# Expert phase, tensor engine: router matmuls split into per-tile pieces placed between the shared-expert matmuls, with the rank and count matmuls moved to the next step

A Trainium2 kernel in raw Bass, reviewed for correctness before it was run.

## The reference

~~~python
import numpy as np
import jax
import jax.numpy as jnp
def _softmax(x, axis=-1):
    return jax.nn.softmax(x, axis=axis)
def _gelu(x):
    return jax.nn.gelu(x, approximate=True)
def _silu(x):
    return jax.nn.silu(x)
def _sigmoid(x):
    return jax.nn.sigmoid(x)
def _layernorm(x, axis=-1, eps=1e-05):
    m = jnp.mean(x, axis=axis, keepdims=True)
    v = jnp.var(x, axis=axis, keepdims=True)
    return (x - m) / jnp.sqrt(v + eps)
def _scatter_add(tgt, idx, src, axis=0):
    return tgt.at[idx].add(src)
def _segment_sum(src, seg, n):
    return jax.ops.segment_sum(src, seg, n)
kernel_name = 'mk_xattn_ffn_d1_seqx_r4_bf0003'
def setup_inputs(seed: int=0):
    np.random.seed(seed)
    _w = jnp.asarray
    def _rec_inputs():
        import jax
        import jax.numpy as jnp
        _rk = jax.random.key(seed)
        x = 7.22e-05 + 1 * jax.random.normal(jax.random.fold_in(_rk, 1), (32, 112, 256), jnp.float32)
        _lenS = 112 - jax.random.randint(jax.random.fold_in(_rk, 7), (32,), 0, max(1, 112 // 4) + 1, jnp.int32)
        _lenS2 = 375 - jax.random.randint(jax.random.fold_in(_rk, 8), (32,), 0, max(1, 375 // 4) + 1, jnp.int32)
        _ctx_768P = jax.random.normal(jax.random.fold_in(_rk, 11), (32, 16, 192), jnp.float32)
        _ctx_768c = jax.random.dirichlet(jax.random.fold_in(_rk, 511), 0.3 * jnp.ones((16,), jnp.float32), (32, 375))
        _ctx_768t = jnp.einsum('bsk,bkd->bsd', _ctx_768c, _ctx_768P)
        _ctx_768t = _ctx_768t * jax.lax.rsqrt(jnp.mean(jnp.square(_ctx_768t)) + 1e-12) * 0.953939
        ctx_768 = 2.09791e-05 + 1.00001 * (_ctx_768t + 0.3 * jax.random.normal(jax.random.fold_in(_rk, 611), (32, 375, 192), jnp.float32))
        return (x, ctx_768)
    x, ctx_768 = _rec_inputs()
    def _L0_xattn_setup():
        import jax, jax.numpy as jnp
        import numpy as np
        HEADS = 8
        DIM_HEAD = 64
        SCALE = DIM_HEAD ** (-0.5)
        key = jax.random.key(seed)
        ks = jax.random.split(key, 7)
        b, n, m = (4, 512, 256)
        qd, cd, inner = (256, 192, HEADS * DIM_HEAD)
        s = lambda fan_in: 1.0 / np.sqrt(fan_in)
        return {'x': jax.random.normal(ks[0], (b, n, qd), jnp.float32), 'context': jax.random.normal(ks[1], (b, m, cd), jnp.float32), 'Wq': jax.random.normal(ks[2], (qd, inner), jnp.float32) * s(qd), 'Wk': jax.random.normal(ks[3], (cd, inner), jnp.float32) * s(cd), 'Wv': jax.random.normal(ks[4], (cd, inner), jnp.float32) * s(cd), 'Wout': jax.random.normal(ks[5], (inner, qd), jnp.float32) * s(inner), 'bout': jax.random.normal(ks[6], (qd,), jnp.float32) * 0.01}
    _L0_xattn_all = _L0_xattn_setup()
    _L0_xattn_in = {k: v for k, v in _L0_xattn_all.items() if k in ('Wq', 'Wk', 'Wv', 'Wout', 'bout')}
    del _L0_xattn_all
    def _L0_ffn_setup():
        import jax, jax.numpy as jnp
        import numpy as np
        B, S, D = (2, 512, 256)
        H = 512
        E = 8
        K = 2
        HS = 512 * 1
        SCALE = 1.0 / float(np.sqrt(D))
        key = jax.random.key(seed)
        ks = jax.random.split(key, 9)
        init = 0.02
        return {'x': jax.random.normal(ks[0], (B, S, D), dtype=jnp.float32), 'Wr': jax.random.normal(ks[1], (D, E), dtype=jnp.float32) * init, 'rb': jnp.zeros((E,), dtype=jnp.float32), 'W1': jax.random.normal(ks[2], (E, D, H), dtype=jnp.float32) * init, 'W2': jax.random.normal(ks[3], (E, H, D), dtype=jnp.float32) * init, 'W3': jax.random.normal(ks[4], (E, D, H), dtype=jnp.float32) * init, 'Ws1': jax.random.normal(ks[5], (D, HS), dtype=jnp.float32) * init, 'Ws2': jax.random.normal(ks[6], (HS, D), dtype=jnp.float32) * init, 'Ws3': jax.random.normal(ks[7], (D, HS), dtype=jnp.float32) * init}
    _L0_ffn_all = _L0_ffn_setup()
    _L0_ffn_in = {k: v for k, v in _L0_ffn_all.items() if k in ('Wr', 'rb', 'W1', 'W2', 'W3', 'Ws1', 'Ws2', 'Ws3')}
    del _L0_ffn_all
    return {'x': x, 'ctx_768': ctx_768, 'L0_xattn_Wq': _L0_xattn_in['Wq'], 'L0_xattn_Wk': _L0_xattn_in['Wk'], 'L0_xattn_Wv': _L0_xattn_in['Wv'], 'L0_xattn_Wout': _L0_xattn_in['Wout'], 'L0_xattn_bout': _L0_xattn_in['bout'], 'L0_ffn_Wr': _L0_ffn_in['Wr'], 'L0_ffn_rb': _L0_ffn_in['rb'], 'L0_ffn_W1': _L0_ffn_in['W1'], 'L0_ffn_W2': _L0_ffn_in['W2'], 'L0_ffn_W3': _L0_ffn_in['W3'], 'L0_ffn_Ws1': _L0_ffn_in['Ws1'], 'L0_ffn_Ws2': _L0_ffn_in['Ws2'], 'L0_ffn_Ws3': _L0_ffn_in['Ws3']}
def reference(x, ctx_768, L0_xattn_Wq, L0_xattn_Wk, L0_xattn_Wv, L0_xattn_Wout, L0_xattn_bout, L0_ffn_Wr, L0_ffn_rb, L0_ffn_W1, L0_ffn_W2, L0_ffn_W3, L0_ffn_Ws1, L0_ffn_Ws2, L0_ffn_Ws3):
    import jax
    import jax.numpy as jnp
    def _L0_xattn_ref(x, context, Wq, Wk, Wv, Wout, bout):
        import jax, jax.numpy as jnp
        import numpy as np
        HEADS = 8
        DIM_HEAD = 64
        SCALE = DIM_HEAD ** (-0.5)
        b, n, _ = x.shape
        m = context.shape[1]
        q = (x @ Wq).reshape(b, n, HEADS, DIM_HEAD)
        k = (context @ Wk).reshape(b, m, HEADS, DIM_HEAD)
        v = (context @ Wv).reshape(b, m, HEADS, DIM_HEAD)
        sim = jnp.einsum('bihd,bjhd->bhij', q, k) * SCALE
        attn = jax.nn.softmax(sim, axis=-1)
        out = jnp.einsum('bhij,bjhd->bihd', attn, v).reshape(b, n, HEADS * DIM_HEAD)
        return out @ Wout + bout
    def _L0_ffn_ref(x, Wr, rb, W1, W2, W3, Ws1, Ws2, Ws3):
        import jax, jax.numpy as jnp
        import numpy as np
        B, S, D = (2, 512, 256)
        H = 512
        E = 8
        K = 2
        HS = 512 * 1
        SCALE = 1.0 / float(np.sqrt(D))
        logits = jnp.einsum('bsd,de->bse', x, Wr) * SCALE
        _, idx = jax.lax.top_k(logits + rb, K)
        gathered = jnp.take_along_axis(logits, idx, axis=-1)
        w = jax.nn.softmax(gathered, axis=-1)
        w_full = jnp.sum(jax.nn.one_hot(idx, E, dtype=x.dtype) * w[..., None], axis=-2)
        h = jnp.einsum('bsd,edh->bseh', x, W1) * jax.nn.silu(jnp.einsum('bsd,edh->bseh', x, W3))
        expert_out = jnp.einsum('bseh,ehd->bsed', h, W2)
        out = jnp.einsum('bsed,bse->bsd', expert_out, w_full)
        hs = jnp.einsum('bsd,dh->bsh', x, Ws1) * jax.nn.silu(jnp.einsum('bsd,dh->bsh', x, Ws3))
        out = out + jnp.einsum('bsh,hd->bsd', hs, Ws2)
        return out
    x = x + _L0_xattn_ref(_layernorm(x, axis=-1), ctx_768, L0_xattn_Wq, L0_xattn_Wk, L0_xattn_Wv, L0_xattn_Wout, L0_xattn_bout)
    x = x + _L0_ffn_ref(_layernorm(x, axis=-1), L0_ffn_Wr, L0_ffn_rb, L0_ffn_W1, L0_ffn_W2, L0_ffn_W3, L0_ffn_Ws1, L0_ffn_Ws2, L0_ffn_Ws3)
    return x
_drawn_inputs = setup_inputs
def setup_inputs(seed=0):
    import zlib
    import numpy as np
    out = dict(_drawn_inputs(seed))
    spreads = {'L0_ffn_rb': (0.0, 0.472)}
    factors = {'L0_xattn_bout': 6.182,
     'L0_ffn_Wr': 8.0,
     'L0_ffn_W1': 3.823,
     'L0_ffn_W2': 3.824,
     'L0_ffn_W3': 3.868,
     'L0_ffn_Ws1': 2.677,
     'L0_ffn_Ws3': 2.714}
    for name, (base, spread) in spreads.items():
        noise = np.random.default_rng([zlib.crc32(name.encode()), seed]).standard_normal(out[name].shape)
        drawn = base * np.exp(spread * noise) if base else spread * noise
        out[name] = jnp.asarray(drawn.astype(out[name].dtype))
    for name, factor in factors.items():
        out[name] = (out[name] * factor).astype(out[name].dtype)
    return out
~~~

## The kernel before

This version passed the check below.

Parts that the change does not touch are left out, as marked.

~~~python
from contextlib import ExitStack
import concourse.bass as bass
from concourse import mybir
F32 = mybir.dt.float32
F32R = mybir.dt.float32r
U32 = mybir.dt.uint32
ALU = mybir.AluOpType
ACT = mybir.ActivationFunctionType
AX = mybir.AxisListType
EPS = 1e-5
def wait(eng, sem, count):
    if not isinstance(count, int) or count > 0:
        eng.wait_ge(sem, count)
UNIT_BANKS = 3
PROLOGUE = ["c00", "c10", "k00", "k10", "k20", "k30", "v00", "xt0", "xt1", "v10", "q0", "c01", "c11"]
UNITS = ["v20", "k01", "k21", "q1", "k11", "c00", "v01", "v11", "w1", "xt0", "c10", "v21", "k31", "xt1", "k20",
         "k00", "k10", "k30", "v00", "q0", "w0", "v10", "c01", "c11"]
LAST_UNITS = ["q1", "v20", "k31", "k01", "k11", "v21", "v11", "v01", "k21", "t0", "t1", "w1", "g0", "g1", "u1",
              "u0", "h1", "h0", "r", "y0", "y1", "w0", "z1"]
def names_of(p, last):
    if last:
        return LAST_UNITS
# ... lines 23 to 32 left out
ALL = "xckqvtwrzguhy"
HI = "xckqvtgh"
DONE = "xckqtwrzuhy"
# ... lines 36 to 63 left out
def build(nc, x, ctx, Wq, Wk, Wv, Wout, bout, Wr, rb, W1, W2, W3, Ws1, Ws2, Ws3, out):
    B, N, D = x.shape
    _, M, C = ctx.shape
    INNER = Wq.shape[1]
    HEADS, DH = 8, INNER // 8
    E, _, H = W1.shape
    TOKENS = B * N
    KR = 125
    KT = M // KR
    ME = M + 1
    CT = C - 128
    PAIRS = B // 2
    N2 = 2 * N
    assert KT * KR == M and CT == 64 and DH == 64 and D == 256 and B % 2 == 0
    QSCALE = DH ** -0.5
    RSCALE = D ** -0.5
    TILES = TOKENS // 128
    CHUNK = 512
    CHUNKS = TOKENS // CHUNK
    TC = CHUNK // 128
    MH = H // 128
    PIECES = 6
    DONE_TILES = 2
# ... lines 87 to 89 left out
    x1_dram = nc.dram_tensor("x1_scratch", (TOKENS, D), F32, kind="Internal").ap()
    HALVES = 2 * E
    wsplit = nc.dram_tensor("w_split_scratch", (HALVES, PIECES, 128, 512), F32, kind="Internal").ap()
    ROW, CAP = 272, TOKENS + 128
    xs_dram = nc.dram_tensor("x_sorted_scratch", (E * CAP, ROW), F32, kind="Internal").ap()
    top = ExitStack()
    sb = lambda name, shape, dt=F32, at=top: at.enter_context(nc.sbuf_tensor(name, shape, dt))
    sem = lambda name: top.enter_context(nc.semaphore(name))
    with top:
# ... lines 99 to 114 left out
        banks = [top.enter_context(nc.psum_tensor(f"banks{i}", [128, 2, 512], F32)) for i in range(4)]
# ... lines 116 to 131 left out
def attention(nc, g):
# ... lines 133 to 146 left out
    sb = lambda name, shape, dt=F32: own.enter_context(nc.sbuf_tensor(name, shape, dt))
    sem = lambda name: own.enter_context(nc.semaphore(name))
    with own:
# ... lines 150 to 179 left out
        S_BANKS, PT_BANKS, O_BANK, U_BANK = banks[0], banks[1], bank[4], bank[5:8]
# ... lines 181 to 208 left out
        AW = [("k", 0), ("k", 1), ("v", 0), ("v", 1), ("q", 0), ("q", 1), ("o", 0), ("o", 1)]
        AW_LOADS = {"k": 48, "v": 48, "q": 32, "o": 16}
        W_HI = {"q": wq_hi, "k": wk_hi, "v": wv_hi, "o": wo_hi}
        W_LO = {"q": wq_lo, "k": wk_lo, "v": wv_lo, "o": wo_lo}
# ... lines 213 to 251 left out
        def _(sp):
# ... lines 253 to 277 left out
            sp.dma_start(x_in[:], x_rows(2, 2)).then_inc(x_loaded, 16)
            sp.wait_ge(unit_made, PROLOGUE.index("c10") + 1)
            load_ctx(2, 0)
            sp.wait_ge(unit_made, PROLOGUE.index("c11") + 1)
            load_ctx(3, 1)
            sp.wait_ge(aw_hi, len(AW))
# ... lines 284 to 473 left out
        def _(act):
            def split_hi(n):
                kind, i = AW[n]
                act.wait_ge(aw_in[kind], AW_LOADS[kind])
                act.activation(piece(W_HI[kind], kind, i), staged(n, kind), ACT.Copy,
                               scale=QSCALE if kind == "q" else 1.0).then_inc(aw_hi, 1)
            def unit(n_made, name, b, ps, n_v=None, at_v=None):
                act.wait_ge(unit_made, n_made)
                if name[0] == "x":
# ... lines 483 to 541 left out
            def body(p):
# ... lines 543 to 617 left out
                if isinstance(p, int) and p == 0:
# ... lines 619 to 622 left out
                    act.wait_ge(router_in, 32)
                    act.activation(wr_split[:, :, 0:E], wr[:], ACT.Copy).then_inc(wr_hi_ready, 1)
            rounds(act, body)
            p = PAIRS - 1
# ... lines 627 to 694 left out
        def _(dve):
# ... lines 696 to 719 left out
            def unit(n_hi, name, b, ps):
                dve.wait_ge(unit_hi, n_hi)
                if name[0] == "x":
                    cols = slice(int(name[2]) * N, (int(name[2]) + 1) * N)
                    dve.tensor_tensor(xT_lo[:, :, cols], ps[:, 0:2 * N].rearrange("p (k n) -> p k n", k=2),
                                      xT_hi[:, :, cols].bitcast(F32), ALU.subtract).then_inc(unit_done, 1)
                elif name[0] == "t":
                    dve.tensor_tensor(firstT_lo[:, int(name[1]), :], ps[:], firstT_hi[:, int(name[1]), :].bitcast(F32),
# ... lines 728 to 831 left out
            def low_of_router():
                dve.wait_ge(wr_hi_ready, 1)
                dve.tensor_tensor(wr_split[:, :, E:], wr[:], wr_split[:, :, 0:E].bitcast(F32), ALU.subtract).then_inc(wr_ready, 1)
            def body(p):
                first = isinstance(p, int) and p == 0
# ... lines 837 to 991 left out
        def _(pe):
# ... lines 993 to 996 left out
            def unit(name, b, ps, before):
                if before:
                    pe.wait_ge(unit_done if before[0] else unit_hi, before[1])
                if name[0] == "x":
                    j = int(name[2])
# ... lines 1002 to 1048 left out
            for n, name in enumerate(PROLOGUE):
# ... lines 1050 to 1059 left out
                if name == "q0":
                    pe.wait_ge(aw_lo["q"], 2)
                    pe.wait_ge(unit_done, prologue_count(PROLOGUE.index("xt1") + 1, DONE))
                before = None
                if n >= UNIT_BANKS:
# ... lines 1065 to 1067 left out
            def shared_down(p, t):
                name = f"y{t}"
                before = bank_before(p, True, name)
                pe.wait_ge(unit_done if before[0] else unit_hi, before[1])
                pe.wait_ge(unit_hi, split_count(p, True, f"h{t}"))
                ps = U_BANK[bank_of(p, True, name)][:, 0:D]
# ... lines 1074 to 1111 left out
            def scores(p, last, s):
# ... lines 1113 to 1115 left out
                if s == 2:
                    pe.wait_ge(unit_done, done_count(p, last, "q1"))
                pe.wait_ge(unit_done, done_count(p, last, f"k{m}1") if i else made_before(p, f"k{m}0"))
                wait(pe, exp_ready, 16 * p + 2 * s)
                for n, (q, k) in enumerate(((q_hi, k_hi), (q_lo, k_hi), (q_hi, k_lo))):
# ... lines 1121 to 1250 left out
def experts(nc, g):
# ... lines 1252 to 1255 left out
    (stats, mean_var, var_eps, rstd, minus_half, firstT_hi, firstT_lo) = (
        g[k] for k in "stats2 mean_var2 var_eps2 rstd2 minus_half2 firstT_hi firstT_lo".split())
    (D, E, H, TILES, CHUNK, CHUNKS, TC, MH, PIECES, RSCALE) = (
        g[k] for k in "D E H TILES CHUNK CHUNKS TC MH PIECES RSCALE".split())
    (stage, w_hi1, w_lo1, ident, bank) = (g[k] for k in "stage w_hi1 w_lo1 ident bank".split())
    BLOCK = 128
    BLOCKS = (2 * TOKENS - 1) // BLOCK + E
    SHARED_FIRST = TILES - DONE_TILES
    STEPS = [("S", t) for t in range(DONE_TILES, TILES)] + [("R", j) for j in range(BLOCKS)]
    LAST = len(STEPS)
    RANK_STEPS = [3 * c + 1 for c in range(CHUNKS)]
    SLOT = PIECES * 1024
    AHEAD = 4
    SCATTER_STEPS = {3: 1, 6: 2}
    ROUND = 12582912.0
    own = ExitStack()
    sb = lambda name, shape, dt=F32: own.enter_context(nc.sbuf_tensor(name, shape, dt))
    sem = lambda name: own.enter_context(nc.semaphore(name))
    with own:
# ... lines 1275 to 1278 left out
        XT_BUF = [0, 1, 0, 2, 1, 0, 2]
        xT_hi = [([firstT_hi] + moreT_hi)[b] for b in XT_BUF]
        xT_lo = [([firstT_lo] + moreT_lo)[b] for b in XT_BUF]
        hT_hi = [sb(f"hT_hi{i}", [128, MH, BLOCK], F32R) for i in range(2)]
        hT_lo = [sb(f"hT_lo{i}", [128, MH, BLOCK], F32R) for i in range(2)]
# ... lines 1284 to 1289 left out
        FREE = TC * 2 * ROW
# ... lines 1291 to 1303 left out
        both_sum = sb("both_sum", [128, E])
        seen = sb("seen", [128, CHUNKS + 1, E], F32R)
        at = sb("at", [128, TC, E])
        picked = sb("picked", [128, 2, TC, E])
# ... lines 1308 to 1332 left out
        to_row, share = sb("to_row", [128, BLOCKS], U32), sb("share", [128, BLOCKS])
        A3, A1, HT, YB, XB = bank[0:2], bank[2:4], bank[4], bank[5], bank[6:8]
        x1_loaded = [sem(f"x1_loaded{c}") for c in range(CHUNKS)]
        consts, seen_zero, upper_zero, ones_ready = sem("consts"), sem("seen_zero"), sem("upper_zero"), sem("ones_ready")
        stats_done, var_ready, var_eps_ready, rstd_only, nbias_half, rstd_ready, xn_ready = (
            sem(n + "2") for n in "stats_done var_ready var_eps_ready rstd_only nbias_half rstd_ready xn_ready".split())
        xT_made, xT_hi_ready, xT_ready = sem("xT_made"), sem("xT_hi_ready"), sem("xT_ready")
        logits_made, logits_ready = sem("logits_made"), sem("logits_ready")
        route = sem("route")
        both_ready, ranks_made, ranks_read, slots_ready = (
# ... lines 1343 to 1347 left out
        z_stored = sem("z_stored")
        a3_made, a1_made, sil_ready, hid_ready = sem("a3_made"), sem("a1_made"), sem("sil_ready"), sem("hid_ready")
        t_made, h_hi_ready, h_ready = sem("t_made"), sem("h_hi_ready"), sem("h_ready")
        y_made, y_added, y_copied = sem("y_made"), sem("y_added"), sem("y_copied")
# ... lines 1352 to 1356 left out
        PAIR = 2 * BLOCK
        shT_hi, shT_lo = ([t[:].rearrange("p m n -> p (m n)").rearrange("p (m n) -> p m n", m=2) for t in ts]
                          for ts in (hT_hi, hT_lo))
        YS = [HT[:, 0:D], YB[:, 0:D]]
        def pair_of(u):
            t = DONE_TILES + 2 * (u // 2)
            return t // TC, slice((t % TC) * BLOCK, (t % TC) * BLOCK + PAIR)
        def shared_done(g):
            return sum(kind == "S" for kind, _ in STEPS[:g])
# ... lines 1366 to 1371 left out
        def _(sp):
            x1_rows = x1_dram.rearrange("(t p) d -> p t d", p=128)
            for c in [2, 0, 1] + list(range(3, CHUNKS)):
                if c == CHUNKS - 1:
                    for i in range(2):
                        sp.wait_ge(x1_stored[i], 16 * (PAIRS + i))
                ts = slice(max(c * TC, DONE_TILES), (c + 1) * TC)
                sp.dma_start(acc[:, ts, :], x1_rows[:, ts, :]).then_inc(x1_loaded[c], 16)
            def fill(e):
                for k in range(2):
                    cols = slice((e % 3) * SLOT + k * SLOT // 2, (e % 3) * SLOT + (k + 1) * SLOT // 2)
                    sp.dma_start(ring[:, cols].bitcast(F32).rearrange("p (m n) -> p m n", m=PIECES),
                                 wsplit[2 * e + k].rearrange("m p n -> p m n")).then_inc(ring_in, 16)
            def store_z(c):
                ts = slice(max(c * TC, DONE_TILES), (c + 1) * TC)
                sp.wait_ge(y_added, TC * (c + 1) - DONE_TILES)
                sp.dma_start(z_rows[:, ts, :], acc[:, ts, :]).then_inc(z_stored, 16)
# ... lines 1389 to 1402 left out
            for i in range(3):
                sp.wait_ge(scattered[i], 16 * 2 * TC * ((CHUNKS + 2 - i) // 3))
            for j in range(AHEAD):
                row = sp.value_load(from_row[0:1, j:j + 1], min_val=0, max_val=E * CAP - BLOCK)
                sp.dma_start(xg[j][:], xs_dram[bass.ds(row, BLOCK), :]).then_inc(xg_in[j], 16)
            for c in range(5, CHUNKS):
                store_z(c)
            sp.wait_ge(z_stored, 16 * CHUNKS)
            for e in range(2, E):
                sp.wait_ge(ring_in, 32 * e)
# ... lines 1413 to 1418 left out
        def _(pool):
            def rstd_of(c):
# ... lines 1421 to 1428 left out
                pool.wait_ge(nbias_half, c)
                pool.tensor_scalar(nbias[:], nbias[:], -1.0, None, ALU.mult).then_inc(rstd_ready, 1)
            rstd_of(1)
            pool.iota(iota_e[:], pattern=[[1, E]], base=0, channel_multiplier=0,
# ... lines 1433 to 1460 left out
            def scatter_rows(c):
                pool.wait_ge(ids_ready, c + 1)
                if c:
                    pool.wait_ge(xn_ready, TC * c)
                else:
                    pool.wait_ge(rows_copied, TC)
                pool.wait_ge(shares_ready, c + 1)
                pool.wait_ge(slots_ready, c + 1)
                for i in range(2):
                    for t in range(TC):
                        n = i * TC + t
                        if n in SCATTER_STEPS:
                            pool.wait_ge(hid_ready, RANK_STEPS[c] + SCATTER_STEPS[n] + 1)
                        pool.indirect_dma_start(
                            out=xs_dram[:, :], out_offset=bass.IndirectOffsetOnAxis(
                                ap=slot_u[:, i, c * TC + t:c * TC + t + 1], axis=0),
                            in_=rows[c % 3][:, t, i, :], in_offset=None).then_inc(scattered[c % 3], 16)
            def scatter_y(j):
                if 1 <= j < 3:
# ... lines 1480 to 1486 left out
                if j == 0:
                    pool.wait_ge(z_stored, 16 * CHUNKS)
                pool.wait_ge(y_copied, j + 1)
                pool.indirect_dma_start(
                    out=outf[:, :], out_offset=bass.IndirectOffsetOnAxis(ap=to_row[:, j:j + 1], axis=0),
                    in_=y_sb[j % 4], in_offset=None, bounds_check=TOKENS - 1, oob_is_err=False,
                    compute_op=ALU.add).then_inc(y_out[j % 2], 16)
            ids(0)
# ... lines 1495 to 1498 left out
            def exp_of(c):
                pool.wait_ge(chosen_ready, c + 1)
                pool.tensor_tensor(chosen_e[:], euler[:], chosen[:], ALU.pow).then_inc(chosen_exp, 1)
            for c in range(CHUNKS):
                exp_of(c)
                if c + 2 < CHUNKS:
                    rstd_of(c + 2)
                scatter_rows(c)
                if c + 2 < CHUNKS:
                    ids(c + 2)
            pool.wait_ge(plan_ready, 1)
# ... lines 1510 to 1512 left out
        def _(act):
            def silu(g):
                act.wait_ge(a3_made, g + 1)
                wait(act, hid_ready, g - 1)
                act.activation(sil[g % 2], A3[g % 2][:], ACT.Silu).then_inc(sil_ready, 1)
            def hi_of_hidden(g):
                if g < SHARED_FIRST:
# ... lines 1520 to 1533 left out
            def hi_of_block(j):
                act.wait_ge(xr_made, j + 1)
                if j >= 2:
                    act.wait_ge(a1_made, step_of(j - 2) + 1)
                act.activation(xr_hi[j % 2][:], XB[j % 2][:, 0:2 * BLOCK].rearrange("p (k n) -> p k n", k=2),
                               ACT.Copy).then_inc(xr_hi_ready, 1)
            def gather(j):
# ... lines 1541 to 1548 left out
            def normed(c):
# ... lines 1550 to 1554 left out
                for t in range(TC):
                    x1_rows = acc[:, c * TC + t, :] if c > 1 else x1_second[:, t, :]
                    src = x1_rows.rearrange("p (o d) -> p o d", o=1).to_broadcast([128, 2, D])
                    act.activation(rows[c % 3][:, t, :, 0:D], src, ACT.Identity, bias=nbias[:, t:t + 1],
                                   scale=rstd[:, t:t + 1]).then_inc(xn_ready, 1)
            def hi_of_x(c):
                for k in range(2):
                    act.wait_ge(xT_made, 2 * (c - 1) + k + 1)
                    if c >= 2 and k == 0:
                        before = max([b for b in range(c) if XT_BUF[b] == XT_BUF[c]], default=None)
                        if before is not None:
                            act.wait_ge(a1_made, TC * (before + 1) - DONE_TILES)
                    act.activation(xT_hi[c][:, k, :], XB[k][:], ACT.Copy).then_inc(xT_hi_ready, 1)
            normed(1)
            for g in range(LAST + 2):
                if g >= 2 and STEPS[g - 2][0] == "R":
                    copy_y(g - 2)
                if 1 <= g <= SHARED_FIRST:
# ... lines 1573 to 1584 left out
                if g < SHARED_FIRST:
                    c, at_step = (g + 3) // 3, (g + 1) % 3
                    if at_step == 0 and c + 1 < CHUNKS:
                        normed(c + 1)
                    if at_step == 1 and 1 <= c < CHUNKS:
                        hi_of_x(c)
        @block.vector
        def _(dve):
# ... lines 1593 to 1603 left out
            def lo_of_x(c):
                for k in range(2):
                    dve.wait_ge(xT_hi_ready, 2 * (c - 1) + k + 1)
                    dve.tensor_tensor(xT_lo[c][:, k, :], XB[k][:], xT_hi[c][:, k, :].bitcast(F32),
                                      ALU.subtract).then_inc(xT_ready, 1)
            def linked(instruction):
                instruction.then_inc(route, 1)
                links[0] += 1
                dve.wait_ge(route, links[0])
            def take_picks(c):
                ts = slice(c * TC, (c + 1) * TC)
                wait(dve, logits_made, c)
                src = (XB[0] if c > 0 else first_logits)[:, 0:TC * 2 * E].rearrange("p (t e) -> p t e", e=2 * E)
                linked(dve.tensor_scalar(part[:], src[:, :, E:], RSCALE, None, ALU.mult))
                dve.scalar_tensor_tensor(logits[:, ts, :], src[:, :, 0:E], RSCALE, part[:],
                                         ALU.mult, ALU.add).then_inc(logits_ready, 1)
# ... lines 1620 to 1639 left out
            def take_slots(c):
                ts = slice(c * TC, (c + 1) * TC)
                dve.wait_ge(chosen_exp, c + 1)
                linked(dve.tensor_tensor(total[:], chosen_e[:, 0, :], chosen_e[:, 1, :], ALU.add))
# ... lines 1644 to 1649 left out
                dve.wait_ge(ranks_made, c + 1)
                dve.tensor_tensor(at[:], XB[1][:, 0:TC * E].rearrange("p (t e) -> p t e", t=TC),
                                  base_e[:].rearrange("p (o e) -> p o e", o=1).to_broadcast([128, TC, E]),
                                  ALU.add).then_inc(ranks_read, 1)
# ... lines 1654 to 1659 left out
            def plan_experts():
                dve.wait_ge(counts_made, 1)
                linked(dve.tensor_copy(count[:], XB[0][:, 0:E]))
                dve.tensor_tensor(row_end[:], count[:], base_e[:], ALU.add).then_inc(ends_ready, 1)
                linked(dve.tensor_scalar(blocks_f[:], count[:], 1.0 / BLOCK, 0.498, ALU.mult, ALU.add))
                linked(dve.tensor_scalar(blocks_f[:], blocks_f[:], ROUND, None, ALU.add))
                linked(dve.tensor_scalar(blocks_f[:], blocks_f[:], -ROUND, 1.0, ALU.add, ALU.max))
                linked(dve.tensor_tensor_scan(blocks_up[:, 1:E + 1], ones_e[:], blocks_f[:], 0.0, ALU.mult, ALU.add))
# ... lines 1668 to 1687 left out
            def plan_rows():
                dve.tensor_scalar(last_row[:], blocks_f[:, E - 1:E], float(BLOCK), float((E - 1) * CAP - BLOCK),
                                  ALU.mult, ALU.add)
                dve.tensor_scalar(ring_at[:], of_block[:, 0, :], float(SLOT), None, ALU.mult)
                dve.tensor_scalar(ring_need[:], expert1[:], 32.0, None, ALU.mult)
                dve.tensor_scalar(ring_free[:], blocks_up[:], float(SHARED_FIRST), None, ALU.add)
                dve.tensor_tensor(within[:], iota_j[:], of_block[:, 1, :], ALU.subtract)
                linked(dve.tensor_scalar(first_row[:], expert1[:], float(CAP), -float(CAP), ALU.mult, ALU.add))
                dve.scalar_tensor_tensor(row_f[:], within[:], float(BLOCK), first_row[:], ALU.mult, ALU.add)
                linked(dve.scalar_tensor_tensor(left[:], within[:], -float(BLOCK), of_block[:, 2, :], ALU.mult, ALU.add))
                dve.tensor_scalar(from_row[:], row_f[:], last_row[:, 0:1], None, ALU.min)
                linked(dve.scalar_tensor_tensor(must_f[:, 1:BLOCKS], within[:, 1:BLOCKS], 0.0, earlier[:, 0:BLOCKS - 1],
                                                ALU.is_le, ALU.add))
                dve.tensor_scalar(must_land[:, 1:BLOCKS], must_f[:, 1:BLOCKS], 16.0, None, ALU.mult)
                dve.scalar_tensor_tensor(outside[:], left[:], iota_p[:, 0:1], dump[:, 0:BLOCKS], ALU.is_le,
                                         ALU.mult).then_inc(plan_ready, 1)
            def take_chosen(c):
                ts = slice(c * TC, (c + 1) * TC)
                linked(dve.tensor_tensor(picked[:], pick[:, :, ts, :],
                                         logits[:, ts, :].rearrange("p (o t) e -> p o t e", o=1).to_broadcast([128, 2, TC, E]),
# ... lines 1708 to 1713 left out
            def hidden(g):
                dve.wait_ge(sil_ready, g + 1)
                dve.wait_ge(a1_made, g + 1)
                wait(dve, h_ready, g - 1)
                wait(dve, t_made, routed_done(max(g - 1, 0)))
                dve.tensor_tensor(hid[g % 2][:], A1[g % 2][:], sil[g % 2], ALU.mult).then_inc(hid_ready, 1)
            def lo_of_hidden(g):
                dve.wait_ge(h_hi_ready, g + 1)
# ... lines 1722 to 1728 left out
            def lo_of_block(j):
                dve.wait_ge(xr_hi_ready, j + 1)
                dve.tensor_tensor(xr_lo[j % 2][:], XB[j % 2][:, 0:2 * BLOCK].rearrange("p (k n) -> p k n", k=2),
                                  xr_hi[j % 2][:].bitcast(F32), ALU.subtract).then_inc(xr_ready, 1)
            def rows_of_block(j):
# ... lines 1734 to 1743 left out
            dve.wait_ge(seen_zero, 1)
            take_picks(0)
            for g in range(LAST + 2):
                if g % 2 and 3 <= g <= SHARED_FIRST + 1:
                    add_y(g - 3)
                    add_y(g - 2)
                if 1 <= g <= LAST:
                    lo_of_hidden(g - 1)
                if g < LAST:
                    hidden(g)
                j = g + 2 - SHARED_FIRST
                if 0 <= j < BLOCKS:
                    lo_of_block(j)
                    rows_of_block(j)
                if g < SHARED_FIRST:
                    c, at_step = (g + 3) // 3, (g + 1) % 3
                    if at_step == 0:
                        if c < CHUNKS:
                            take_picks(c)
                    elif at_step == 1:
                        if c < CHUNKS:
                            lo_of_x(c)
                        if 0 <= c - 1 < CHUNKS:
                            take_chosen(c - 1)
                    elif c + 1 < CHUNKS:
                        statistics(c + 1)
                    if g in RANK_STEPS:
                        take_slots(RANK_STEPS.index(g))
                    if g == RANK_STEPS[-1] + 1:
                        plan_experts()
                    if g == RANK_STEPS[-1] + 2:
                        plan_blocks()
                    if g == RANK_STEPS[-1] + 3:
                        plan_sums()
                        plan_rows()
        @block.tensor
        def _(pe):
            ring_off = {}
            def six(o, xs, ws):
                for k in range(2):
                    (hi, lo), (whi, wlo) = xs[k], ws[k]
                    pe.matmul(o, hi, whi, start=(k == 0), stop=False)
                    pe.matmul(o, hi, wlo, start=False, stop=False)
                    mm = pe.matmul(o, lo, whi, start=False, stop=(k == 1))
                return mm
            def up_shared(o, u, first):
                c, at = pair_of(u)
                for mm in range(2):
                    for k in range(2):
                        base = 1024 - 1024 * first + k * H + (2 * (u % 2) + mm) * 128
                        whi, wlo = w_hi1[:, base:base + 128], w_lo1[:, base:base + 128]
                        ps = o[:, mm * PAIR:(mm + 1) * PAIR]
                        pe.matmul(ps, whi, xT_hi[c][:, k, at], start=(k == 0), stop=False)
                        pe.matmul(ps, whi, xT_lo[c][:, k, at], start=False, stop=False)
                        last = pe.matmul(ps, wlo, xT_hi[c][:, k, at], start=False, stop=(k == 1))
                return last
            def tokens(g):
                n = STEPS[g][1]
                return [(xr_hi[n % 2][:, k, :], xr_lo[n % 2][:, k, :]) for k in range(2)]
            def weights_up(g, first):
                off = ring_off[STEPS[g][1]]
                at = [k * SLOT // 2 + (0 if first else H) for k in range(2)]
                return [(ring[:, bass.ds(off + a, H)], ring[:, bass.ds(off + a + 3 * H, H)]) for a in at]
            def weights_down(g, m):
                off = ring_off[STEPS[g][1]]
                a = (m // 2) * SLOT // 2 + 2 * H + (m % 2) * D
                return ring[:, bass.ds(off + a, D)], ring[:, bass.ds(off + a + 3 * H, D)]
            def up3(g):
                kind, n = STEPS[g]
                if kind == "R":
                    pe.wait_ge(xr_ready, n + 1)
                    pe.wait_ge(ring_in, pe.value_load(ring_need[0:1, n:n + 1], min_val=32, max_val=32 * E))
                elif n % TC == 0 and n > 0:
                    pe.wait_ge(xT_ready, 2 * (n // TC))
                wait(pe, sil_ready, g - 1)
                if kind == "S":
                    up_shared(A3[g % 2], g, False).then_inc(a3_made, 1)
                    return
                six(A3[g % 2][:], tokens(g), weights_up(g, False)).then_inc(a3_made, 1)
            def up1(g):
                wait(pe, hid_ready, g - 1)
                if STEPS[g][0] == "S":
                    up_shared(A1[g % 2], g, True).then_inc(a1_made, 1)
                    return
                six(A1[g % 2][:], tokens(g), weights_up(g, True)).then_inc(a1_made, 1)
            def turn(g):
                pe.wait_ge(hid_ready, g + 1)
                wait(pe, h_ready, g)
                if g == SHARED_FIRST:
                    pe.wait_ge(y_added, SHARED_FIRST)
                for m in range(MH):
                    mm = pe.transpose(HT[:, m * BLOCK:(m + 1) * BLOCK], hid[g % 2][:, m * BLOCK:(m + 1) * BLOCK], ident[:])
                mm.then_inc(t_made, 1)
            def down_shared(q):
                pe.wait_ge(h_hi_ready, 2 * q + 2)
                wait(pe, y_added, 2 * q)
                cols = [slice(2048 + m * D, 2048 + (m + 1) * D) for m in range(MH)]
                tiles = [slice(i * BLOCK, (i + 1) * BLOCK) for i in range(2)]
                for i, at in enumerate(tiles):
                    for n, w in enumerate((w_hi1, w_lo1)):
                        for m in range(MH):
                            pe.matmul(YS[i], shT_hi[m // 2][:, m % 2, at], w[:, cols[m]], start=(n == 0 and m == 0), stop=False)
                pe.wait_ge(h_ready, 2 * q + 2)
                for i, at in enumerate(tiles):
                    for m in range(MH):
                        mm = pe.matmul(YS[i], shT_lo[m // 2][:, m % 2, at], w_hi1[:, cols[m]], start=False,
                                       stop=(m == MH - 1))
                    mm.then_inc(y_made, 1)
            def down(g):
                pe.wait_ge(h_hi_ready, g + 1)
                wait(pe, y_added, shared_done(g))
                wait(pe, y_copied, routed_done(g))
                ws = [weights_down(g, m) for m in range(MH)]
                for n in range(2):
                    for m in range(MH):
                        pe.matmul(YB[:, 0:D], hT_hi[g % 2][:, m, :], ws[m][n], start=(m == 0 and n == 0), stop=False)
                pe.wait_ge(h_ready, g + 1)
                for m in range(MH):
                    mm = pe.matmul(YB[:, 0:D], hT_lo[g % 2][:, m, :], ws[m][0], start=False, stop=(m == MH - 1))
                mm.then_inc(y_made, 1)
            def turn_block(j):
                pe.wait_ge(xg_in[j % 4], 16 * (j // 4 + 1))
                wait(pe, xr_ready, j - 1)
                if j < 2:
                    pe.wait_ge(plan_ready, 1)
                for k in range(2):
                    mm = pe.transpose(XB[j % 2][:, k * BLOCK:(k + 1) * BLOCK], xg[j % 4][:, k * 128:(k + 1) * 128], ident[:])
                mm.then_inc(xr_made, 1)
            def turn_rows(c):
                pe.wait_ge(xn_ready, TC * c)
                wait(pe, xT_ready, 2 * (c - 1))
                wait(pe, logits_ready, c)
                wait(pe, ranks_read, c - 1)
                for k in range(2):
                    for t in range(TC):
                        mm = pe.transpose(XB[k][:, t * 128:(t + 1) * 128], rows[c % 3][:, t, 0, k * 128:(k + 1) * 128],
                                          ident[:])
                    mm.then_inc(xT_made, 1)
            def router(c):
                pe.wait_ge(xT_ready, 2 * c)
                for t in range(TC):
                    tok = slice(t * 128, (t + 1) * 128)
                    for k in range(2):
                        for hl, v in enumerate((xT_hi[c], xT_lo[c])):
                            mm = pe.matmul(XB[0][:, t * 2 * E:(t + 1) * 2 * E], v[:, k, tok], wr_split[:, k, :],
                                           start=(k == 0 and hl == 0), stop=(k == 1 and hl == 1))
                mm.then_inc(logits_made, 1)
            def ranks(c):
                pe.wait_ge(both_ready, c + 1)
                wait(pe, xT_ready, 2 * min(c + 1, CHUNKS - 1))
                if c == 0:
                    pe.wait_ge(ones_ready, 2)
                o, b = XB[1], c * TC
                pe.matmul(o[:, 0:TC * E], upper[:], both[:, b:b + TC, :].rearrange("p t e -> p (t e)"),
                          start=True, stop=False)
                for t in range(TC - 1):
                    pe.matmul(o[:, (t + 1) * E:TC * E].rearrange("p (t e) -> p t e", e=E), ones[:],
                              both[:, b + t:b + t + 1, :].to_broadcast([128, TC - 1 - t, E]), start=False, stop=False)
                pe.matmul(o[:, 0:TC * E].rearrange("p (t e) -> p t e", e=E), ones[:],
                          seen[:, c:c + 1, :].to_broadcast([128, TC, E]), start=False, stop=True).then_inc(ranks_made, 1)
            def counts():
                pe.wait_ge(logits_ready, CHUNKS)
                pe.matmul(XB[0][:, 0:E], ones[:], seen[:, CHUNKS, :], start=True, stop=True).then_inc(counts_made, 1)
            for g in range(LAST + 1):
                if g < LAST:
                    up3(g)
                if g > SHARED_FIRST:
                    turn(g - 1)
                if g < LAST:
                    up1(g)
                j = g + 2 - SHARED_FIRST
                if 0 <= j < BLOCKS:
                    turn_block(j)
                if g < SHARED_FIRST:
                    c, at_step = (g + 3) // 3, (g + 1) % 3
                    if at_step == 1 and c < CHUNKS:
                        turn_rows(c)
                    if at_step == 2 and c < CHUNKS:
                        router(c)
                    if g in RANK_STEPS:
                        ranks(RANK_STEPS.index(g))
                        if g == RANK_STEPS[-1]:
                            counts()
                if g + 1 < LAST and STEPS[g + 1][0] == "R":
                    n = STEPS[g + 1][1]
                    if n == 0:
                        pe.wait_ge(plan_ready, 1)
                    ring_off[n] = pe.value_load(ring_at[0:1, n:n + 1], min_val=0, max_val=2 * SLOT)
                if 2 <= g <= SHARED_FIRST and g % 2 == 0:
                    down_shared(g // 2 - 1)
                if g > SHARED_FIRST:
                    down(g - 1)
_INS = ['x', 'ctx_768', 'L0_xattn_Wq', 'L0_xattn_Wk', 'L0_xattn_Wv', 'L0_xattn_Wout', 'L0_xattn_bout',
        'L0_ffn_Wr', 'L0_ffn_rb', 'L0_ffn_W1', 'L0_ffn_W2', 'L0_ffn_W3', 'L0_ffn_Ws1', 'L0_ffn_Ws2', 'L0_ffn_Ws3']
def kernel(**inputs):
    import numpy as _np
    import concourse.bacc as _bacc
    from concourse import mybir as _mybir
    from concourse.bass_utils import run_bass_kernel_spmd as _run
    nc = _bacc.Bacc("TRN2", target_bir_lowering=False, num_devices=1)
    arrays, args = {}, []
    for name in _INS:
        a = _np.ascontiguousarray(inputs[name])
        arrays[f"in_{name}"] = a
        args.append(nc.dram_tensor(f"in_{name}", a.shape, _mybir.dt.from_np(a.dtype), kind="ExternalInput").ap())
    out = nc.dram_tensor("out_0", inputs["x"].shape, _mybir.dt.float32, kind="ExternalOutput").ap()
    build(nc, *args, out)
    r = _run(nc, [arrays], core_ids=[0])
    return r.results[0]["out_0"]
~~~

## The change

The router's small matmuls used to run as one block of sixteen at the end of a step. They now run one token tile at a time between the longer matmul groups of the shared expert: tiles 0 and 1 inside `up1`, and tiles 2 and 3 inside `down_shared` or the following `up3`, according to which of the two comes next. The rank and count matmuls move behind the next step's `up3`, so the tensor engine has independent work while the vector engine prepares their inputs. The arithmetic is meant to stay the same.

~~~diff
--- before.py
+++ after.py
@@ -1785,9 +1785,9 @@
                     pe.matmul(o, hi, whi, start=(k == 0), stop=False)
                     pe.matmul(o, hi, wlo, start=False, stop=False)
                     mm = pe.matmul(o, lo, whi, start=False, stop=(k == 1))
                 return mm
-            def up_shared(o, u, first):
+            def up_shared(o, u, first, c_r=None, t_r=None):
                 c, at = pair_of(u)
                 for mm in range(2):
                     for k in range(2):
                         base = 1024 - 1024 * first + k * H + (2 * (u % 2) + mm) * 128
@@ -1795,9 +1795,12 @@
                         ps = o[:, mm * PAIR:(mm + 1) * PAIR]
                         pe.matmul(ps, whi, xT_hi[c][:, k, at], start=(k == 0), stop=False)
                         pe.matmul(ps, whi, xT_lo[c][:, k, at], start=False, stop=False)
                         last = pe.matmul(ps, wlo, xT_hi[c][:, k, at], start=False, stop=(k == 1))
-                return last
+                    if mm == 1:
+                        last.then_inc(a1_made if first else a3_made, 1)
+                    if c_r is not None:
+                        router_tile(c_r, t_r + mm)
             def tokens(g):
                 n = STEPS[g][1]
                 return [(xr_hi[n % 2][:, k, :], xr_lo[n % 2][:, k, :]) for k in range(2)]
             def weights_up(g, first):
@@ -1816,15 +1819,15 @@
                 elif n % TC == 0 and n > 0:
                     pe.wait_ge(xT_ready, 2 * (n // TC))
                 wait(pe, sil_ready, g - 1)
                 if kind == "S":
-                    up_shared(A3[g % 2], g, False).then_inc(a3_made, 1)
+                    up_shared(A3[g % 2], g, False, router_chunk(g - 2) if g % 2 else None, 2)
                     return
                 six(A3[g % 2][:], tokens(g), weights_up(g, False)).then_inc(a3_made, 1)
             def up1(g):
                 wait(pe, hid_ready, g - 1)
                 if STEPS[g][0] == "S":
-                    up_shared(A1[g % 2], g, True).then_inc(a1_made, 1)
+                    up_shared(A1[g % 2], g, True, router_chunk(g - 1), 0)
                     return
                 six(A1[g % 2][:], tokens(g), weights_up(g, True)).then_inc(a1_made, 1)
             def turn(g):
                 pe.wait_ge(hid_ready, g + 1)
@@ -1833,17 +1836,19 @@
                     pe.wait_ge(y_added, SHARED_FIRST)
                 for m in range(MH):
                     mm = pe.transpose(HT[:, m * BLOCK:(m + 1) * BLOCK], hid[g % 2][:, m * BLOCK:(m + 1) * BLOCK], ident[:])
                 mm.then_inc(t_made, 1)
-            def down_shared(q):
+            def down_shared(q, c_r):
                 pe.wait_ge(h_hi_ready, 2 * q + 2)
                 wait(pe, y_added, 2 * q)
                 cols = [slice(2048 + m * D, 2048 + (m + 1) * D) for m in range(MH)]
                 tiles = [slice(i * BLOCK, (i + 1) * BLOCK) for i in range(2)]
                 for i, at in enumerate(tiles):
                     for n, w in enumerate((w_hi1, w_lo1)):
                         for m in range(MH):
                             pe.matmul(YS[i], shT_hi[m // 2][:, m % 2, at], w[:, cols[m]], start=(n == 0 and m == 0), stop=False)
+                    if c_r is not None:
+                        router_tile(c_r, 2 + i)
                 pe.wait_ge(h_ready, 2 * q + 2)
                 for i, at in enumerate(tiles):
                     for m in range(MH):
                         mm = pe.matmul(YS[i], shT_lo[m // 2][:, m % 2, at], w_hi1[:, cols[m]], start=False,
@@ -1878,17 +1883,21 @@
                     for t in range(TC):
                         mm = pe.transpose(XB[k][:, t * 128:(t + 1) * 128], rows[c % 3][:, t, 0, k * 128:(k + 1) * 128],
                                           ident[:])
                     mm.then_inc(xT_made, 1)
-            def router(c):
-                pe.wait_ge(xT_ready, 2 * c)
-                for t in range(TC):
-                    tok = slice(t * 128, (t + 1) * 128)
-                    for k in range(2):
-                        for hl, v in enumerate((xT_hi[c], xT_lo[c])):
-                            mm = pe.matmul(XB[0][:, t * 2 * E:(t + 1) * 2 * E], v[:, k, tok], wr_split[:, k, :],
-                                           start=(k == 0 and hl == 0), stop=(k == 1 and hl == 1))
-                mm.then_inc(logits_made, 1)
+            def router_tile(c, t):
+                if t == 0:
+                    pe.wait_ge(xT_ready, 2 * c)
+                tok = slice(t * 128, (t + 1) * 128)
+                for k in range(2):
+                    for hl, v in enumerate((xT_hi[c], xT_lo[c])):
+                        mm = pe.matmul(XB[0][:, t * 2 * E:(t + 1) * 2 * E], v[:, k, tok], wr_split[:, k, :],
+                                       start=(k == 0 and hl == 0), stop=(k == 1 and hl == 1))
+                if t == TC - 1:
+                    mm.then_inc(logits_made, 1)
+            def router_chunk(g):
+                c = (g + 2) // 3
+                return c if g % 3 == 1 and 1 <= c < CHUNKS else None
             def ranks(c):
                 pe.wait_ge(both_ready, c + 1)
                 wait(pe, xT_ready, 2 * min(c + 1, CHUNKS - 1))
                 if c == 0:
@@ -1906,8 +1915,12 @@
                 pe.matmul(XB[0][:, 0:E], ones[:], seen[:, CHUNKS, :], start=True, stop=True).then_inc(counts_made, 1)
             for g in range(LAST + 1):
                 if g < LAST:
                     up3(g)
+                if g - 1 in RANK_STEPS:
+                    ranks(RANK_STEPS.index(g - 1))
+                    if g - 1 == RANK_STEPS[-1]:
+                        counts()
                 if g > SHARED_FIRST:
                     turn(g - 1)
                 if g < LAST:
                     up1(g)
@@ -1917,21 +1930,15 @@
                 if g < SHARED_FIRST:
                     c, at_step = (g + 3) // 3, (g + 1) % 3
                     if at_step == 1 and c < CHUNKS:
                         turn_rows(c)
-                    if at_step == 2 and c < CHUNKS:
-                        router(c)
-                    if g in RANK_STEPS:
-                        ranks(RANK_STEPS.index(g))
-                        if g == RANK_STEPS[-1]:
-                            counts()
                 if g + 1 < LAST and STEPS[g + 1][0] == "R":
                     n = STEPS[g + 1][1]
                     if n == 0:
                         pe.wait_ge(plan_ready, 1)
                     ring_off[n] = pe.value_load(ring_at[0:1, n:n + 1], min_val=0, max_val=2 * SLOT)
                 if 2 <= g <= SHARED_FIRST and g % 2 == 0:
-                    down_shared(g // 2 - 1)
+                    down_shared(g // 2 - 1, router_chunk(g - 1))
                 if g > SHARED_FIRST:
                     down(g - 1)
 _INS = ['x', 'ctx_768', 'L0_xattn_Wq', 'L0_xattn_Wk', 'L0_xattn_Wv', 'L0_xattn_Wout', 'L0_xattn_bout',
         'L0_ffn_Wr', 'L0_ffn_rb', 'L0_ffn_W1', 'L0_ffn_W2', 'L0_ffn_W3', 'L0_ffn_Ws1', 'L0_ffn_Ws2', 'L0_ffn_Ws3']
~~~

## The check

The check is the build for the chip, then a run in the instruction-level simulator with its race detector on. The run must end, and the outputs must be finite and agree with the reference within bounds. The ways it can end:

A. it passes
B. a data race: two accesses to the same memory (SBUF, PSUM or DRAM) that nothing orders, a PSUM bank conflict among them
C. a semaphore race: a wait that different increments can meet, or an increment or clear that is not ordered with a wait and can change what the wait sees
D. deadlock or hang: instructions wait on each other for ever, whether the build finds the cycle, the simulator stops, or the run times out
E. NaN or inf turns up in an output or on the way
F. wrong values: finite, but they differ from the reference by more than the check allows
G. a read of memory that was never written or still holds another tile's data, or an access out of bounds
H. the build refuses the kernel: no space, an operand or instruction that the hardware rules do not allow, or a check of the builder such as low-precision accumulation
I. the chip stops the program with an error

## The review, before the run

The numbers are TILES = 28, CHUNKS = 7, TC = 4, SHARED_FIRST = 26 and RANK_STEPS = 1, 4, ..., 19. `router_chunk(g)` returns c for g = 3c-2, with c = 1..6.

**Tiles 0 and 1.** `up1(g)` passes `router_chunk(g - 1)`, so these tiles run at g = 3c-1: 2, 5, 8, 11, 14, 17. Each chunk gets them once. `router_tile` waits for `xT_ready >= 2c` at t = 0, so `hi_of_x` and `lo_of_x` have finished reading XB[0]. `turn_rows(c)` has already waited for `logits_ready >= c`. This part is safe.

**Tiles 2 and 3.** There are two call sites, and each chunk needs exactly one of them.
- `down_shared(g // 2 - 1, router_chunk(g - 1))` runs at even g. The chunk is not None at g = 2, 8, 14, which gives c = 1, 3, 5.
- `router_chunk(g - 2) if g % 2 else None` in `up3` needs g % 3 == 0 and odd g. That is g = 3, 9, 15, where `router_chunk(1)`, `router_chunk(7)` and `router_chunk(13)` are again 1, 3, 5.

Chunks 1, 3 and 5 therefore compute tiles 2 and 3 twice. Chunks 2, 4 and 6 never compute them: their `up1` falls on g = 5, 11, 17, no `down_shared` runs there, and `up3` at 6, 12, 18 is even and passes None. The parity test is the opposite of what the even `down_shared` needs.

**What the second pass does.** At g = 2 `down_shared` runs `router_tile(1, 3)` and raises `logits_made` to 1. On DVE at g = 2, `take_picks(1)` passes `wait(dve, logits_made, c)` and reads XB[0][:, 0:64] in two instructions. PE then enters `up3(3)` and rewrites XB[0][:, 32:64] with `start=True`.

PE's waits between the two passes are `h_ready >= 2` and `sil_ready >= 2`. The first comes from `lo_of_hidden(1)`, which DVE runs before `take_picks(1)`. The second comes from ACT's `silu(1)`, which does not depend on `take_picks(1)`. The wait on `logits_ready` sits in `turn_rows(2)`, after `up3(3)`. Nothing orders the PE write with the DVE read of the same bytes and bank. The Trainium skill's PSUM page makes the same bank and quadrant under two engines an error even at disjoint columns.

**Later damage.** The second pass also raises `logits_made` to 2. `take_picks(2)` at DVE g = 5 can then pass without chunk 2's router. Of PE's semaphores, `hidden(5)` waits only for `a1_made >= 6`, which is raised before `router_tile(2, 1)`, so that read is unordered too. Columns 32:64 still hold transposed activations from `turn_rows(2)`, so routing for half of chunks 2, 4 and 6 would be wrong.

**Hang.** The increments total 6 (at g = 2, 3, 8, 9, 14, 15), and each `take_picks(c)` finds its count. No wait starves. All increments come from PE in order, so no wait can be met by rival engines.

**Moved ranks.** `ranks(c)` runs at PE g = 3c+2 after `up3`. `take_slots(c)` waits for it at DVE g = 3c+1. That `up3` needs only `sil_ready >= 3c+1` and older `xT_ready` counts, so there is no cycle. XB[1] is guarded by `xT_ready` before the write and `ranks_read` before reuse. `counts` still waits for `logits_ready >= 7`.

**xT buffer reuse.** The latest router read of chunk 1 is in `up3(3)`, and chunk 4 overwrites the buffer after `a1_made >= 6`. Chunk 3's latest router read is in `up3(9)`, against 14. Both are safe.

**Accumulation groups.** Router tiles go to bank 6; A1, A3 and YS use banks 2-3, 0-1 and 4-5. Interleaving open groups across banks is safe. `a1_made` and `a3_made` are raised on the last matmul of mm = 1, so they cover both halves.

**Build.** `router_tile` and `router_chunk` are defined before any call runs, and no shape changes.

The least trusted line is the `up3` call with `if g % 2 else None`. The unordered XB[0] access at step 3 precedes any comparison of outputs.

A 2%, B 83%, C 2%, D 2%, E 1%, F 8%, G 1%, H 1%, I 0%

Forecast: B

## The result

The version failed with a data race.

~~~text
PsumBankConflict: PSUM bank conflict (core 0): DVE READ(banks3) and the earlier PE WRITE(banks3) both use PSUM bank 6, partitions 0-31, and nothing orders them: the earlier instruction is PE instruction #4663 and engine DVE is only synchronized with PE instructions through #4645. Two engines may not access one 2048-byte PSUM bank within the same 32-partition quadrant at the same time, reads included and whether or not their bytes overlap (here partitions 0-127 on PE and 0-127 on DVE): the bank is one single-ported RAM per partition and the hardware does not arbitrate. On trn2 the NEFF runs to completion and NRT reports TRAINIUM_NC_ERROR_TYPE_PSUM_COLLISION (NRT_EXEC_COMPLETED_WITH_ERR, code 1004), a colliding read can return corrupted data and a colliding Activation or DVE write is mostly dropped; measured for every pairing of a PE write, an Activation read or write and a DVE read or write in one block, clean across quadrants and across banks. Order the two with a semaphore wait, or put them on different banks. (neuron-cc's scheduler fences such pairs, in a pass concourse does not run; Tile serializes the accesses to each PSUM bank.)
Prior Instruction I-8243 :  PE Matmult out=[dt.float32@banks3_set+32:[[1024, 128], [1, 16]]] in=[dt.float32r@wr_split_set+16:[[32, 128], [1, 16]], dt.float32r@moreT_lo0_set+768:[[1024, 128], [1, 128]]] start_tensor_calc=False stop_tensor_calc=True tile_size=(128, 128) tile_position=(0, 0) 
Current Instruction I-6717 : DVE TensorScalarPtr wait:S[logits_made]>=1 out=[dt.float32@part_set:[[32, 128], [1, 32]]] in=[dt.float32@banks3_set+8:[[1024, 128], [16, 4], [1, 8]], 0.0625] op0=AluOpType.mult reverse0=False op1=AluOpType.bypass reverse1=False apply_transpose=False is_tensor_scalar_addr=False is_scalar_tensor_tensor=False is_tensor_tensor_scan=False negate_second_output=False  update:S[route]++1
~~~

## The repair

A later version passed the same check. Against the failing version:

~~~diff
--- before.py
+++ after.py
@@ -1814,19 +1814,19 @@
             def up3(g):
                 kind, n = STEPS[g]
                 if kind == "R":
                     pe.wait_ge(xr_ready, n + 1)
                     pe.wait_ge(ring_in, pe.value_load(ring_need[0:1, n:n + 1], min_val=32, max_val=32 * E))
                 elif n % TC == 0 and n > 0:
                     pe.wait_ge(xT_ready, 2 * (n // TC))
                 wait(pe, sil_ready, g - 1)
                 if kind == "S":
-                    up_shared(A3[g % 2], g, False, router_chunk(g - 2) if g % 2 else None, 2)
+                    up_shared(A3[g % 2], g, False, router_chunk(g - 2) if g % 2 == 0 else None, 2)
                     return
                 six(A3[g % 2][:], tokens(g), weights_up(g, False)).then_inc(a3_made, 1)
             def up1(g):
                 wait(pe, hid_ready, g - 1)
                 if STEPS[g][0] == "S":
                     up_shared(A1[g % 2], g, True, router_chunk(g - 1), 0)
                     return
                 six(A1[g % 2][:], tokens(g), weights_up(g, True)).then_inc(a1_made, 1)
             def turn(g):
~~~

## Why

**The fault.** `router_chunk(g)` returns c at g = 3c-2, so `up1` does tiles 0 and 1 of chunk c at step 3c-1. Tiles 2 and 3 should follow exactly once, from one of two call sites.

- `down_shared(g // 2 - 1, router_chunk(g - 1))` runs only at even steps. It catches 3c-1 = 2, 8, 14, which are chunks 1, 3 and 5.
- `up_shared(A3[g % 2], g, False, router_chunk(g - 2) if g % 2 else None, 2)` names a chunk at g = 3c, but only for odd g. That gives g = 3, 9, 15, which are chunks 1, 3 and 5 again.

Odd chunks therefore get tiles 2 and 3 twice, and chunks 2, 4 and 6 never get them. The parity test selects the same chunks as `down_shared` instead of the others.

**How the message comes about.** At PE step 2, `down_shared` runs `router_tile(1, 3)`, whose last matmul raises `logits_made` to 1. DVE, at its step 2, runs `take_picks(1)`, waits for `logits_made` >= 1 and reads XB[0], which is bank 6. The tool prints this read as `wait:S[logits_made]>=1` with input `banks3_set+8:[[1024, 128], [16, 4], [1, 8]]`. These are the E: halves of all four tiles, the source of `part`.

PE goes on into `up3(3)` and repeats `router_tile(1, 2)`. The prior instruction matches its last matmul. The output at `banks3_set+32` is tile 2. The input `moreT_lo0_set+768` is k = 1 (512) plus token 256, in the buffer that `XT_BUF` gives to chunks 1 and 4. Chunk 4 never reaches tile 2.

The instruction numbers agree. After the matmul that raises `logits_made`, PE issues 8 `shT_lo` matmuls, 6 in the first half of `up3(3)`, and 4 for tile 2, which makes 18. The tool says DVE is ordered through #4645 and the conflict is with #4663, a distance of 18. This count takes each matmul as one numbered instruction, with waits attached to instructions.

In between, PE waits for `h_ready` >= 2 and `sil_ready` >= 2. Neither needs `take_picks(1)` to have read the bank. The wait that would, `wait(pe, logits_ready, c)` in `turn_rows(2)`, comes later in step 3, after `up3(3)` and `up1(3)`.

**The repair.** One condition changes: `if g % 2 else None` becomes `if g % 2 == 0 else None`. `up3` now names a chunk at g = 6, 12, 18, which are chunks 2, 4 and 6. `down_shared` keeps 1, 3 and 5.

Each chunk has every tile once, and `logits_made` rises once per chunk, after tile 3. After that, the next PE write to bank 6 is `turn_rows(c + 1)`, or `counts` after chunk 6. Both wait for the `logits_ready` increment from `take_picks(c)`. This is a cure: it removes the second write and also supplies the missing tiles. It does not merely silence the check.

The rest of the change stays as it was and passes: the moved `ranks` and `counts`, the increments inside `up_shared`, and tiles 0 and 1 in `up1`.

**Not settled.** The failing run stopped at the first conflict. The early `take_picks(2)`, made possible by the second `logits_made` increment, and the wrong routing for even chunks follow from the code but were not run.

## On a chip

Yes, it would do harm. The PSUM page says that a matmul write and a VectorE read in one bank and quadrant at the same time end in status 1004, mostly with a corrupted read; whether the two really overlap in time on a chip is not shown. Apart from timing, the code never computes tiles 2 and 3 of chunks 2, 4 and 6, so their routing would come from stale bank contents (from the code, not run).

## The review in hindsight

The review was right, in letter and in place. The deciding step was to list both call sites with numbers: `down_shared` names a chunk at g = 2, 8, 14, "which gives c = 1, 3, 5", and the odd-step condition in `up3` names one at g = 3, 9, 15, which are "again 1, 3, 5". That showed a doubled write and an omitted one before the ordering of the second pass was considered.

It then listed PE's waits between the two passes, `h_ready >= 2` and `sil_ready >= 2`. It showed that neither depends on `take_picks(1)`, and placed the protecting `logits_ready` wait in `turn_rows(2)`, after `up3(3)`. The tool reported that pair: the DVE read for `part` against the second pass of tile 2.

It kept wrong values as the second choice at 8% and explained why the race comes first. It cleared the moved `ranks` and the buffer reuse, and the passing repair leaves those lines alone. No real flaw shows.

## What to carry to other kernels

When a block of work is split over several call sites chosen by modulus or parity, tabulate for every chunk which site runs each piece, and confirm that each piece runs exactly once. A piece that runs twice can break the meaning of the completion semaphore: here the consumer is released by the first pass while the producer goes on to write the PSUM bank again. Then find the producer's next write to that bank and check that a wait on the consumer stands before it in program order.
